# Flow phase: PSUM layout of the per-step neighbour sums, with the matmuls that fill them and the vector adds that drain them

A Trainium2 kernel in raw Bass, reviewed for correctness before it was run.

## The reference

~~~python
import numpy as np
import jax
import jax.numpy as jnp
def _softmax(x, axis=-1):
    return jax.nn.softmax(x, axis=axis)
def _gelu(x):
    return jax.nn.gelu(x, approximate=True)
def _silu(x):
    return jax.nn.silu(x)
def _sigmoid(x):
    return jax.nn.sigmoid(x)
def _layernorm(x, axis=-1, eps=1e-05):
    m = jnp.mean(x, axis=axis, keepdims=True)
    v = jnp.var(x, axis=axis, keepdims=True)
    return (x - m) / jnp.sqrt(v + eps)
def _scatter_add(tgt, idx, src, axis=0):
    return tgt.at[idx].add(src)
def _segment_sum(src, seg, n):
    return jax.ops.segment_sum(src, seg, n)
kernel_name = 'mk_gnn_ffn_d2_gnn_r8_a59c07'
def setup_inputs(seed: int=0):
    np.random.seed(seed)
    _w = jnp.asarray
    def _rec_inputs():
        import jax
        import jax.numpy as jnp
        _gk = jax.random.key(seed)
        x = -0.0003713 + 1 * jax.random.normal(jax.random.fold_in(_gk, 1), (6250, 256), jnp.float32)
        _s = jax.random.randint(jax.random.fold_in(_gk, 2), (100000,), 0, 6250, jnp.int32)
        _d = jax.random.randint(jax.random.fold_in(_gk, 3), (100000,), 0, 6250, jnp.int32)
        _loop = jnp.arange(6250, dtype=jnp.int32)
        src = jnp.concatenate([_s, _d, _loop])
        dst = jnp.concatenate([_d, _s, _loop])
        _o = jnp.argsort(dst, stable=True)
        src = src[_o]
        dst = dst[_o]
        return (x, src, dst)
    x, src, dst = _rec_inputs()
    def _L0_gnn_setup():
        import jax, jax.numpy as jnp
        import numpy as np
        N_NODES = 6250
        N_EDGES = 312500
        WIDTH = 256
        LN_EPS = 1e-05
        def gcn_conv(x, edge_index, W, b):
            n = x.shape[0]
            loops = jnp.arange(n, dtype=edge_index.dtype)
            src = jnp.concatenate([edge_index[0], loops])
            dst = jnp.concatenate([edge_index[1], loops])
            deg = jax.ops.segment_sum(jnp.ones_like(dst, dtype=x.dtype), dst, num_segments=n)
            dinv = jnp.where(deg > 0, jax.lax.rsqrt(deg), 0.0)
            norm = dinv[src] * dinv[dst]
            h = x @ W.T
            msgs = norm[:, None] * h[src]
            out = jax.ops.segment_sum(msgs, dst, num_segments=n)
            return out + b
        def layer_norm(x, gamma, beta):
            mu = jnp.mean(x, axis=-1, keepdims=True)
            var = jnp.mean(jnp.square(x - mu), axis=-1, keepdims=True)
            return (x - mu) * jax.lax.rsqrt(var + LN_EPS) * gamma + beta
        key = jax.random.key(seed)
        k1, k2, k3, k4 = jax.random.split(key, 4)
        x = jax.random.normal(k1, (N_NODES, WIDTH), dtype=jnp.float32)
        edge_index = jax.random.randint(k2, (2, N_EDGES), 0, N_NODES, dtype=jnp.int64)
        W = jax.random.normal(k3, (WIDTH, WIDTH), dtype=jnp.float32) / np.sqrt(WIDTH)
        b = jax.random.normal(k4, (WIDTH,), dtype=jnp.float32) * 0.01
        gamma = jnp.ones((WIDTH,), dtype=jnp.float32)
        beta = jnp.zeros((WIDTH,), dtype=jnp.float32)
        return {'x': x, 'edge_index': edge_index, 'W': W, 'b': b, 'gamma': gamma, 'beta': beta}
    _L0_gnn_all = _L0_gnn_setup()
    _L0_gnn_in = {k: v for k, v in _L0_gnn_all.items() if k in ('W', 'b', 'gamma', 'beta')}
    del _L0_gnn_all
    def _L0_ffn_setup():
        import jax, jax.numpy as jnp
        import numpy as np
        NUM_EXPERTS = 8
        TOP_K = 2
        B, S, D = (8, 1024, 256)
        def _moe(tokens, router_w, w1, b1, w2, b2):
            N = tokens.shape[0]
            E = router_w.shape[0]
            logits = tokens.astype(jnp.float32) @ router_w.astype(jnp.float32).T
            probs = jax.nn.softmax(logits, axis=-1)
            rw, re = jax.lax.top_k(probs, TOP_K)
            if TOP_K > 1:
                rw = rw / jnp.maximum(rw.sum(-1, keepdims=True), 1e-12)
            rw = rw.astype(tokens.dtype)
            combine = jnp.zeros((N, E), tokens.dtype).at[jnp.arange(N)[:, None], re].set(rw)
            out = tokens
            for e in range(E):
                h = jax.nn.gelu(tokens @ w1[e] + b1[e], approximate=False)
                y = h @ w2[e] + b2[e]
                out = out + combine[:, e:e + 1] * y
            return out
        key = jax.random.key(seed)
        ks = jax.random.split(key, 4)
        scale = 1.0 / np.sqrt(D).astype(np.float32)
        return {'input_embeddings': jax.random.normal(ks[0], (B, S, D), jnp.float32), 'router_w': jax.random.normal(ks[1], (NUM_EXPERTS, D), jnp.float32) * scale, 'w1': jax.random.normal(ks[2], (NUM_EXPERTS, D, D), jnp.float32) * scale, 'b1': jnp.zeros((NUM_EXPERTS, D), jnp.float32), 'w2': jax.random.normal(ks[3], (NUM_EXPERTS, D, D), jnp.float32) * scale, 'b2': jnp.zeros((NUM_EXPERTS, D), jnp.float32)}
    _L0_ffn_all = _L0_ffn_setup()
    _L0_ffn_in = {k: v for k, v in _L0_ffn_all.items() if k in ('router_w', 'w1', 'b1', 'w2', 'b2')}
    del _L0_ffn_all
    def _L1_gnn_setup():
        import jax, jax.numpy as jnp
        import numpy as np
        N, DIM, H, C, E = (6250, 256, 4, 64, 100000)
        NEG_SLOPE = 0.2
        LN_EPS = 1e-05
        key = jax.random.key(seed)
        ks = jax.random.split(key, 8)
        x = jax.random.normal(ks[0], (N, DIM), dtype=jnp.float32)
        edge_index = jax.random.randint(ks[1], (2, E), 0, N, dtype=jnp.int64)
        W = jax.random.normal(ks[2], (DIM, H * C), dtype=jnp.float32) * (1.0 / np.sqrt(DIM))
        a_src = jax.random.normal(ks[3], (H, C), dtype=jnp.float32) * (1.0 / np.sqrt(C))
        a_dst = jax.random.normal(ks[4], (H, C), dtype=jnp.float32) * (1.0 / np.sqrt(C))
        bias_gat = jnp.zeros((DIM,), dtype=jnp.float32)
        W_res = jax.random.normal(ks[5], (DIM, DIM), dtype=jnp.float32) * (1.0 / np.sqrt(DIM))
        b_res = jnp.zeros((DIM,), dtype=jnp.float32)
        gamma = jnp.ones((DIM,), dtype=jnp.float32)
        beta = jnp.zeros((DIM,), dtype=jnp.float32)
        return {'x': x, 'edge_index': edge_index, 'W': W, 'a_src': a_src, 'a_dst': a_dst, 'bias_gat': bias_gat, 'W_res': W_res, 'b_res': b_res, 'gamma': gamma, 'beta': beta}
    _L1_gnn_all = _L1_gnn_setup()
    _L1_gnn_in = {k: v for k, v in _L1_gnn_all.items() if k in ('W', 'a_src', 'a_dst', 'bias_gat', 'W_res', 'b_res', 'gamma', 'beta')}
    del _L1_gnn_all
    def _L1_ffn_setup():
        import math
        import jax, jax.numpy as jnp
        import numpy as np
        CAPACITY_FACTOR = 1.25
        key = jax.random.key(seed)
        ks = jax.random.split(key, 5)
        B, L, D, F, E = (8, 1024, 256, 1024, 8)
        h = jax.random.normal(ks[0], (B, L, D), dtype=jnp.float32)
        gate_w = jax.random.normal(ks[1], (D, E), dtype=jnp.float32) * 0.02
        gate_b = jnp.zeros((E,), dtype=jnp.float32)
        w1 = jax.random.normal(ks[2], (E, D, F), dtype=jnp.float32) * (1.0 / math.sqrt(D))
        b1 = jnp.zeros((E, F), dtype=jnp.float32)
        w2 = jax.random.normal(ks[3], (E, F, D), dtype=jnp.float32) * (1.0 / math.sqrt(F))
        b2 = jnp.zeros((E, D), dtype=jnp.float32)
        return {'h': h, 'gate_w': gate_w, 'gate_b': gate_b, 'w1': w1, 'b1': b1, 'w2': w2, 'b2': b2}
    _L1_ffn_all = _L1_ffn_setup()
    _L1_ffn_in = {k: v for k, v in _L1_ffn_all.items() if k in ('gate_w', 'gate_b', 'w1', 'b1', 'w2', 'b2')}
    del _L1_ffn_all
    return {'x': x, 'src': src, 'dst': dst, 'L0_gnn_W': _L0_gnn_in['W'], 'L0_gnn_b': _L0_gnn_in['b'], 'L0_gnn_gamma': _L0_gnn_in['gamma'], 'L0_gnn_beta': _L0_gnn_in['beta'], 'L0_ffn_router_w': _L0_ffn_in['router_w'], 'L0_ffn_w1': _L0_ffn_in['w1'], 'L0_ffn_b1': _L0_ffn_in['b1'], 'L0_ffn_w2': _L0_ffn_in['w2'], 'L0_ffn_b2': _L0_ffn_in['b2'], 'L1_gnn_W': _L1_gnn_in['W'], 'L1_gnn_a_src': _L1_gnn_in['a_src'], 'L1_gnn_a_dst': _L1_gnn_in['a_dst'], 'L1_gnn_bias_gat': _L1_gnn_in['bias_gat'], 'L1_gnn_W_res': _L1_gnn_in['W_res'], 'L1_gnn_b_res': _L1_gnn_in['b_res'], 'L1_gnn_gamma': _L1_gnn_in['gamma'], 'L1_gnn_beta': _L1_gnn_in['beta'], 'L1_ffn_gate_w': _L1_ffn_in['gate_w'], 'L1_ffn_gate_b': _L1_ffn_in['gate_b'], 'L1_ffn_w1': _L1_ffn_in['w1'], 'L1_ffn_b1': _L1_ffn_in['b1'], 'L1_ffn_w2': _L1_ffn_in['w2'], 'L1_ffn_b2': _L1_ffn_in['b2']}
def reference(x, src, dst, L0_gnn_W, L0_gnn_b, L0_gnn_gamma, L0_gnn_beta, L0_ffn_router_w, L0_ffn_w1, L0_ffn_b1, L0_ffn_w2, L0_ffn_b2, L1_gnn_W, L1_gnn_a_src, L1_gnn_a_dst, L1_gnn_bias_gat, L1_gnn_W_res, L1_gnn_b_res, L1_gnn_gamma, L1_gnn_beta, L1_ffn_gate_w, L1_ffn_gate_b, L1_ffn_w1, L1_ffn_b1, L1_ffn_w2, L1_ffn_b2):
    import jax
    import jax.numpy as jnp
    def _L0_gnn_ref(x, edge_index, W, b, gamma, beta):
        import jax, jax.numpy as jnp
        import numpy as np
        N_NODES = 6250
        N_EDGES = 312500
        WIDTH = 256
        LN_EPS = 1e-05
        def gcn_conv(x, edge_index, W, b):
            n = x.shape[0]
            loops = jnp.arange(n, dtype=edge_index.dtype)
            src = jnp.concatenate([edge_index[0], loops])
            dst = jnp.concatenate([edge_index[1], loops])
            deg = jax.ops.segment_sum(jnp.ones_like(dst, dtype=x.dtype), dst, num_segments=n)
            dinv = jnp.where(deg > 0, jax.lax.rsqrt(deg), 0.0)
            norm = dinv[src] * dinv[dst]
            h = x @ W.T
            msgs = norm[:, None] * h[src]
            out = jax.ops.segment_sum(msgs, dst, num_segments=n)
            return out + b
        def layer_norm(x, gamma, beta):
            mu = jnp.mean(x, axis=-1, keepdims=True)
            var = jnp.mean(jnp.square(x - mu), axis=-1, keepdims=True)
            return (x - mu) * jax.lax.rsqrt(var + LN_EPS) * gamma + beta
        h = gcn_conv(x, edge_index, W, b)
        h = layer_norm(h, gamma, beta)
        h = jax.nn.relu(h)
        return h
    def _L0_ffn_ref(input_embeddings, router_w, w1, b1, w2, b2):
        import jax, jax.numpy as jnp
        import numpy as np
        NUM_EXPERTS = 8
        TOP_K = 2
        B, S, D = (8, 1024, 256)
        def _moe(tokens, router_w, w1, b1, w2, b2):
            N = tokens.shape[0]
            E = router_w.shape[0]
            logits = tokens.astype(jnp.float32) @ router_w.astype(jnp.float32).T
            probs = jax.nn.softmax(logits, axis=-1)
            rw, re = jax.lax.top_k(probs, TOP_K)
            if TOP_K > 1:
                rw = rw / jnp.maximum(rw.sum(-1, keepdims=True), 1e-12)
            rw = rw.astype(tokens.dtype)
            combine = jnp.zeros((N, E), tokens.dtype).at[jnp.arange(N)[:, None], re].set(rw)
            out = tokens
            for e in range(E):
                h = jax.nn.gelu(tokens @ w1[e] + b1[e], approximate=False)
                y = h @ w2[e] + b2[e]
                out = out + combine[:, e:e + 1] * y
            return out
        b, s, d = input_embeddings.shape
        tokens = input_embeddings.reshape(b * s, d)
        return _moe(tokens, router_w, w1, b1, w2, b2).reshape(b, s, d)
    def _L1_gnn_ref(x, edge_index, W, a_src, a_dst, bias_gat, W_res, b_res, gamma, beta):
        import jax, jax.numpy as jnp
        import numpy as np
        N, DIM, H, C, E = (6250, 256, 4, 64, 100000)
        NEG_SLOPE = 0.2
        LN_EPS = 1e-05
        n = x.shape[0]
        loops = jnp.arange(n, dtype=edge_index.dtype)
        src = jnp.concatenate([edge_index[0], loops])
        dst = jnp.concatenate([edge_index[1], loops])
        h = (x @ W).reshape(n, H, C)
        al_src = jnp.einsum('nhc,hc->nh', h, a_src)
        al_dst = jnp.einsum('nhc,hc->nh', h, a_dst)
        e = jax.nn.leaky_relu(al_src[src] + al_dst[dst], NEG_SLOPE)
        emax = jax.ops.segment_max(e, dst, num_segments=n)
        ee = jnp.exp(e - emax[dst])
        denom = jax.ops.segment_sum(ee, dst, num_segments=n)
        alpha = ee / (denom[dst] + 1e-16)
        msg = h[src] * alpha[:, :, None]
        out = jax.ops.segment_sum(msg, dst, num_segments=n)
        out = out.reshape(n, H * C) + bias_gat
        y = out + x @ W_res + b_res
        mu = jnp.mean(y, axis=-1, keepdims=True)
        var = jnp.mean((y - mu) ** 2, axis=-1, keepdims=True)
        return gamma * (y - mu) * jax.lax.rsqrt(var + LN_EPS) + beta
    def _L1_ffn_ref(h, gate_w, gate_b, w1, b1, w2, b2):
        import math
        import jax, jax.numpy as jnp
        import numpy as np
        CAPACITY_FACTOR = 1.25
        B, L, D = h.shape
        E = gate_w.shape[1]
        T = B * L
        C = max(1, math.ceil(CAPACITY_FACTOR * T / E))
        x = h.reshape(T, D)
        logits = x @ gate_w + gate_b
        probs = jax.nn.softmax(logits, axis=-1)
        idx = jnp.argmax(probs, axis=-1)
        prb = jnp.take_along_axis(probs, idx[:, None], axis=1)[:, 0]
        one_hot = jax.nn.one_hot(idx, E, dtype=jnp.float32)
        pos = (jnp.cumsum(one_hot, axis=0) * one_hot).sum(-1).astype(jnp.int32) - 1
        kept = pos < C
        pos_safe = jnp.where(kept, pos, C)
        buf = jnp.zeros((E, C, D), dtype=h.dtype).at[idx, pos_safe].set(x, mode='drop')
        hmid = jax.nn.relu(jnp.einsum('ecd,edf->ecf', buf, w1) + b1[:, None, :])
        ybuf = jnp.einsum('ecf,efd->ecd', hmid, w2) + b2[:, None, :]
        pos_g = jnp.minimum(pos, C - 1)
        y_tok = ybuf[idx, pos_g] * (prb * kept)[:, None]
        y = y_tok.reshape(B, L, D)
        y = jnp.nan_to_num(y, nan=0.0, posinf=10000.0, neginf=-10000.0)
        return y
    edge_index = jnp.stack([src, dst])
    x = x + _L0_gnn_ref(_layernorm(x, axis=-1), edge_index, L0_gnn_W, L0_gnn_b, L0_gnn_gamma, L0_gnn_beta)
    x = x + _L0_ffn_ref(_layernorm(x, axis=-1)[None], L0_ffn_router_w, L0_ffn_w1, L0_ffn_b1, L0_ffn_w2, L0_ffn_b2)[0]
    x = x + _L1_gnn_ref(_layernorm(x, axis=-1), edge_index, L1_gnn_W, L1_gnn_a_src, L1_gnn_a_dst, L1_gnn_bias_gat, L1_gnn_W_res, L1_gnn_b_res, L1_gnn_gamma, L1_gnn_beta)
    x = x + _L1_ffn_ref(_layernorm(x, axis=-1)[None], L1_ffn_gate_w, L1_ffn_gate_b, L1_ffn_w1, L1_ffn_b1, L1_ffn_w2, L1_ffn_b2)[0]
    return x
_drawn_inputs = setup_inputs
def setup_inputs(seed=0):
    import zlib
    import numpy as np
    out = dict(_drawn_inputs(seed))
    spreads = {'L0_gnn_gamma': (1.0, 0.2),
     'L0_gnn_beta': (0.0, 0.1),
     'L0_ffn_b1': (0.0, 0.338),
     'L0_ffn_b2': (0.0, 0.1),
     'L1_gnn_bias_gat': (0.0, 0.1),
     'L1_gnn_b_res': (0.0, 0.1),
     'L1_gnn_gamma': (1.0, 0.2),
     'L1_gnn_beta': (0.0, 0.1),
     'L1_ffn_gate_b': (0.0, 0.268),
     'L1_ffn_b1': (0.0, 0.8),
     'L1_ffn_b2': (0.0, 0.8)}
    factors = {}
    for name, (base, spread) in spreads.items():
        noise = np.random.default_rng([zlib.crc32(name.encode()), seed]).standard_normal(out[name].shape)
        drawn = base * np.exp(spread * noise) if base else spread * noise
        out[name] = jnp.asarray(drawn.astype(out[name].dtype))
    for name, factor in factors.items():
        out[name] = (out[name] * factor).astype(out[name].dtype)
    return out
~~~

## The kernel before

This version passed the check below.

Parts that the change does not touch are left out, as marked.

~~~python
from contextlib import ExitStack
import concourse.bass as bass
from concourse import mybir
ALU = mybir.AluOpType
ACT = mybir.ActivationFunctionType
AX_X = mybir.AxisListType.X
F32 = mybir.dt.float32
BF16 = mybir.dt.bfloat16
I32 = mybir.dt.int32
U32 = mybir.dt.uint32
P = 128
NODES = 6250
D = 256
KC = D // P
NB = -(-NODES // P)
TAIL = NODES - (NB - 1) * P
EDGES = 206250
T = 2
GROUP = T * P
NG = -(-EDGES // GROUP)
NGP = NG + 1
HCH = 16
ECOLS = -(-EDGES // (P * HCH)) * HCH
PAD_DST = 8191
STEPS = NG + NB - 1
W = 16
SPW = W // T
NW = -(-STEPS // SPW)
STEPS4 = NW * SPW
SQ = -(-STEPS4 // P)
BANK = 512
H = 4
C = D // H
HW_ = C + 1
RW = H * HW_
RA = RW + H
WH = W * H
MASK = 3 * P + 2
LN_EPS = 1e-5
E = 8
NEG = -1.0e38
F = 1024
CAP = -(-5 * NODES // (4 * E))
PITCH = -(-CAP // P) * P
# ... lines 45 to 100 left out
def memory(nc, ctx, phase, spent=None):
    def sb(name, shape, dt=F32):
        return ctx.enter_context(nc.sbuf_tensor(f"{phase}_{name}", shape, dt))
    def ps(name, width):
        return ctx.enter_context(nc.psum_tensor(f"{phase}_{name}", [P, 512], F32))[:, 0:width]
    def sem(name):
        made = ctx.enter_context(nc.semaphore(f"{phase}_{name}"))
        if spent is not None:
            spent.append(made)
        return made
    return sb, ps, sem
def start_phase(nc, a, g):
    with ExitStack() as ctx:
        sb, ps, sem = memory(nc, ctx, "start", g["spent"])
        SET = 7
        SETS = NB // SET
        EDGES_AT = (1, 3, 5)
        LAST = NGP - (SQ - 1) * P
# ... lines 119 to 181 left out
        with ExitStack() as counted:
            deg_rows = [counted.enter_context(nc.sbuf_tensor(f"start_deg_rows{k}", [P, SET, GROUP + 1], I32)) for k in range(2)]
        iota_i = deg_rows[0][:, :, :].rearrange("p s e -> p (s e)")[:, 0:SQ * P]
        DEEP = 6
        parts = [sb(f"parts{k}", [P, 3, D], BF16) for k in range(DEEP)]
        step_ps = [ps(f"step_ps{k}", 512)[0:1, :] for k in range(2)]
        small_ps = ps("small_ps", 512)
        blk_ps = small_ps[:, 0:2 * SQ].rearrange("p (q n) -> p q n", n=2)
        groups_ps = small_ps[:, 28:29]
# ... lines 191 to 199 left out
        reach_ps = small_ps[:, 32:32 + 2 * NB]
        edge_ps = ps("edge_ps", T * P).rearrange("p (t e) -> p t e", t=T)
        xt_ps = [ps(f"xt_ps{k}", 512).rearrange("p (c n) -> p c n", c=KC) for k in range(2)]
        row_ps = [ps(f"row_ps{k}", D) for k in range(2)]
        own = sem("own")
        iotas = sem("iotas")
# ... lines 206 to 476 left out
        def _(act):
# ... lines 478 to 500 left out
            def scaled(i):
                at_least(act, rows_out[i % DEEP], 16 * (i // DEEP))
                rows = tile_at(g["acc"], i, RA)[:, 0:D]
                s.activation(parts[i % DEEP][:, 0, :], rows, ACT.Copy, scale=g["dinv"][:, i:i + 1])
                s.activation(rows, rows, ACT.Copy, scale=g["dinv"][:, i:i + 1]).then_inc(high_ready, 1)
            act.wait_ge(w_turned, 1)
            s.copy(w_t[:, :, :], xt_ps[0][:, :, :]).then_inc(w_ready, 1)
# ... lines 508 to 529 left out
        def _(pe):
# ... lines 531 to 558 left out
            def turn(i):
# ... lines 560 to 563 left out
                ins.then_inc(xn_turned, 1)
            def rows(i):
                pe.wait_ge(xn_t_ready, i + 1)
                at_least(pe, rows_kept, i - 1)
# ... lines 568 to 579 left out
            for i in range(NB + 1):
                if i < NB:
                    turn(i)
                if i:
                    rows(i - 1)
                m, at = divmod(i, SET)
                if at in EDGES_AT and m < SQ:
                    turn_edges(3 * m + EDGES_AT.index(at))
            pe.wait_ge(reach_ready, 1)
            reach_flat, next_flat = (r[:, :, :].rearrange("p n b -> p (n b)") for r in (reach, reach_next))
            t.matmul(reach_ps[:, :], step_back[:, :], reach_flat, start=True, stop=False)
            t.matmul(reach_ps[:, :], corner[:, :], next_flat, start=False, stop=True).then_inc(degrees, 1)
            pe.wait_ge(degrees, 4)
            t.matmul(dinv_t_ps[:, :], degree[:, :], g["ident"][:, :], start=True, stop=True).then_inc(degrees, 1)
# ... lines 594 to 607 left out
def flow_phase(nc, a, g):
    with ExitStack() as ctx:
        sb, ps, sem = memory(nc, ctx, "flow")
        RING = 14
        AHEAD = 7
        LAP = 70
        STARTS = (0, 18, 35, 53)
        PER = 4
        NA = RW + H
        LAPS = STEPS // LAP
        assert LAP % RING == 0 and LAP % (2 * AHEAD) == 0 and STARTS[2] * 2 == LAP
        assert all((LAP * q + at) * NB >= STEPS * (PER * q + c) for q in range(LAPS + 1) for c, at in enumerate(STARTS))
        assert LAPS * PER == NB - 1 and STEPS - LAPS * LAP <= STARTS[1]
        index = g["edges"][0]
        rows = [sb(f"rows{k}", [P, T, 3 * D], BF16) for k in range(RING)]
        onehot = [sb(f"onehot{k}", [P, AHEAD * T, P], BF16) for k in range(2)]
        w1 = sb("w1", [P, E, KC, D])
        w2 = sb("w2", [P, E, KC, D])
# ... lines 626 to 629 left out
        router = sb("router", [P, KC, E])
        bias = sb("bias", [P, D])
        gamma = sb("gamma", [P, D])
        beta = sb("beta", [P, D])
        node = sb("node", [P, D])
        x_blk = [sb(f"x_blk{k}", [P, D]) for k in range(PER)]
        stats = sb("stats", [P, 3, 6])
        mv = sb("mv", [P, 3, 2])
        root = sb("root", [P, 3])
        rstd = sb("rstd", [P, 3])
        xn = sb("xn", [P, D])
        xn_t = [sb(f"xn_t{k}", [P, KC, P]) for k in range(2)]
        down = sb("down", [P, E])
        lg = sb("lg", [P, E])
        ex = sb("ex", [P, E])
        pr = sb("pr", [P, E])
        first = sb("first", [P, E])
        second = sb("second", [P, E])
        rest = sb("rest", [P, E])
        eq = sb("eq", [P, E])
        s1 = sb("s1", [P, 8])
        comb = [sb(f"comb{k}", [P, E]) for k in range(2)]
        comb_t = sb("comb_t", [E, P])
        hid = [sb(f"hid{k}", [P, KC, P]) for k in range(2)]
        w_in = sb("w_in", [P, KC, D])
        w_res = sb("w_res", [P, KC, D])
        w_aug = sb("w_aug", [P, KC, NA])
        a_src = sb("a_src", [P, D])
        a_dst = sb("a_dst", [P, D])
        prod = sb("prod", [P, KC, D])
        res_bias = sb("res_bias", [P, D])
        res_bias2 = sb("res_bias2", [P, D])
        next_beta = sb("next_beta", [P, D])
        xn2 = sb("xn2", [P, D])
        xn2_t = sb("xn2_t", [P, KC, P])
        row = [sb(f"row{k}", [P, RW]) for k in range(2)]
        res = [sb(f"res{k}", [P, D]) for k in range(2)]
        left = sb("left", [P, NB, H])
        iota_ps = ps("iota_ps", P)
        sum_ps = [ps(f"sum_ps{k}", D) for k in range(2)]
        front_ps = ps("front_ps", 512)
        turn_ps = front_ps[:, 0:D].rearrange("p (c n) -> p c n", c=KC)
        logit_ps = front_ps[:, D:D + E]
        combt_ps = front_ps[:, D + P:D + 2 * P]
        hid_ps = [ps(f"hid_ps{k}", D).rearrange("p (c n) -> p c n", c=KC) for k in range(2)]
        y_ps = [ps(f"y_ps{k}", NA) for k in range(2)]
        own = sem("own")
        rows_in = [sem(f"rows_in{k}") for k in range(RING)]
        onehot_ready = sem("onehot_ready")
        summed = sem("summed")
        added = sem("added")
        loaded = sem("loaded")
        turned_w = sem("turned_w")
        weights_ready = sem("weights_ready")
        aug_ready = sem("aug_ready")
        x_loaded = [sem(f"x_loaded{k}") for k in range(PER)]
        x_out = [sem(f"x_out{k}") for k in range(2)]
        rows_out = [sem(f"rows_out{k}") for k in range(2)]
        var_ready = [sem(f"var_ready{k}") for k in range(3)]
        root_ready = [sem(f"root_ready{k}") for k in range(3)]
        xn_ready = sem("xn_ready")
        xn_turned = sem("xn_turned")
        xn_t_ready = sem("xn_t_ready")
        logits_ready = sem("logits_ready")
        lg_ready = sem("lg_ready")
        exp_ready = sem("exp_ready")
        comb_ready = sem("comb_ready")
        comb_turned = sem("comb_turned")
        comb_t_ready = sem("comb_t_ready")
        hid_ready = sem("hid_ready")
        gelu_ready = sem("gelu_ready")
        y_ready = sem("y_ready")
        y_added = sem("y_added")
        xn2_ready = sem("xn2_ready")
        xn2_turned = sem("xn2_turned")
        xn2_t_ready = sem("xn2_t_ready")
        products_ready = sem("products_ready")
        rows_ready = sem("rows_ready")
        res_ready = sem("res_ready")
        block = ctx.enter_context(nc.Block())
        NY = E + 1
        NLOAD = 15
        def quarters(j):
            for c in range(PER):
                at = STARTS[c]
                yield c, at, (STARTS + (LAP,))[c + 1] - at, j * PER + c - 1
        def has(n, stage):
            return not isinstance(n, int) or 0 <= n - stage < NB
        def laps(eng, lap):
            lap(0)
# ... lines 720 to 723 left out
        def _(pool):
            for n in range(STEPS):
                at_least(pool, summed, n - RING + 1)
                for t in range(T):
                    nc.gpsimd.indirect_dma_start(
                        out=rows[n % RING][:, t, :], out_offset=None, in_=g["table0"][:, :],
                        in_offset=bass.IndirectOffsetOnAxis(ap=index[:, n * T + t:n * T + t + 1], axis=0)
                        ).then_inc(rows_in[n % RING], 16)
            pool.wait_ge(xn_ready, NB)
            nc.gpsimd.memset(g["acc"][:, :], 0.0)
        @block.sync
        def _(sp):
            with nc.allow_non_contiguous_dma(reason="rows broadcast"):
                for t, src in ((b1_in[:, :], a["L0_ffn_b1"].rearrange("e (c p) -> (e c) p", p=P)),
                               (router_in[:, :], a["L0_ffn_router_w"]),
# ... lines 739 to 753 left out
                sp.sem_clear(used)
            def load(n, c):
                k = (c + PER) % PER
                at = row_of(nc, sp, g, n)
                if has(n, PER):
                    sp.wait_ge(x_out[k % 2], (n - k % 2) * 8 - 16)
                sp.dma_start(x_blk[k][:, :], a["x"][bass.ds(at, P), :]).then_inc(x_loaded[k], 16)
            def store(b, c):
                k = (c + PER) % PER
                at = row_of(nc, sp, g, b)
                sp.wait_ge(rows_ready, b + 1)
                sp.dma_start(g["table1"][bass.ds(at, P), :], row[k % 2][:, :]).then_inc(rows_out[k % 2], 16)
                sp.wait_ge(res_ready, b + 1)
                sp.dma_start(g["x_mid"][bass.ds(at, P), :], x_blk[k][:, :]).then_inc(x_out[k % 2], 16)
                sp.dma_start(g["residual"][bass.ds(at, P), :], res[k % 2][:, :]).then_inc(rows_out[k % 2], 16)
            def lap(j):
                for c, _, _, n in quarters(j):
                    if has(n + 1, 0):
                        load(n + 1, c)
                    if has(n, 2):
                        store(n - 2, c - 3)
            laps(sp, lap)
            for k in range(2):
                count = (NB + 1 - k) // 2
                sp.wait_ge(x_out[k], 16 * count)
                sp.wait_ge(rows_out[k], 32 * count)
        @block.vector
        def _(dve):
            v = nc.vector
            ch = Chain(dve, own)
            def onehots(w, k):
                at_least(dve, summed, (w - 1) * AHEAD)
                dst = tile_at(g["edges"][1], w, AHEAD * T).unsqueeze(2).broadcast_to([P, AHEAD * T, P])
                v.tensor_tensor(onehot[k][:, :, :], iota_ps[:, :].unsqueeze(1).broadcast_to([P, AHEAD * T, P]), dst,
                                ALU.is_equal).then_inc(onehot_ready, 1)
            def add(step, i, at):
                into = g["acc"][:, bass.ds(at, D)]
                dve.wait_ge(summed, step + 1)
                at_least(dve, added, step)
                v.tensor_tensor(into, sum_ps[i % 2][:, :], into, ALU.add).then_inc(added, 1)
            def prepare_weights():
                dve.wait_ge(loaded, 16 * NLOAD)
                v.tensor_scalar(down[:, :], g["iota"][:, 0:E], -1.0, float(E), ALU.mult, ALU.add)
                heads = w_aug[:, :, 0:RW].rearrange("p c (h n) -> p c h n", n=HW_)
                for c in range(KC):
                    v.tensor_copy(heads[:, c, :, 0:C], w_in[:, c, :].rearrange("p (h n) -> p h n", h=H))
                    v.tensor_tensor(prod[:, c, :], w_in[:, c, :], a_src[:, :], ALU.mult)
                dve.drain()
                for c in range(KC):
                    v.reduce_sum(heads[:, c, :, C:HW_], prod[:, c, :].rearrange("p (h n) -> p h n", h=H), AX_X)
                dve.drain()
                for c in range(KC):
                    v.tensor_tensor(prod[:, c, :], w_in[:, c, :], a_dst[:, :], ALU.mult)
                v.tensor_tensor(res_bias[:, :], res_bias[:, :], res_bias2[:, :], ALU.add)
                dve.drain()
                for c in range(KC):
                    ins = v.reduce_sum(w_aug[:, c, RW:NA], prod[:, c, :].rearrange("p (h n) -> p h n", h=H), AX_X)
                ins.then_inc(aug_ready, 1)
            def norm_stats(which, src):
                v.bn_stats(stats[:, which, :], src)
                dve.drain()
                v.bn_aggr(mv[:, which, :], stats[:, which, :]).then_inc(var_ready[which], 1)
            def rooted(which, n):
                dve.wait_ge(root_ready[which], n + 1)
                ch.link(v.reciprocal(rstd[:, which:which + 1], root[:, which:which + 1]))
            def from_sums(n):
                ch.link(v.scalar_tensor_tensor(node[:, :], tile_at(g["acc"], n, RA)[:, 0:D], g["dinv"][:, bass.ds(n, 1)],
                                               bias[:, :], ALU.mult, ALU.add))
                norm_stats(0, node[:, :])
            def normed(n):
                rooted(0, n)
                ch.link(v.tensor_scalar(node[:, :], node[:, :], mv[:, 0, 0:1], rstd[:, 0:1], ALU.subtract, ALU.mult))
                ch.link(v.tensor_tensor(node[:, :], node[:, :], gamma[:, :], ALU.mult))
                ch.note(v.tensor_tensor(node[:, :], node[:, :], beta[:, :], ALU.add))
            def joined(n, k):
                ch.settle()
                dve.wait_ge(x_loaded[k], (n - k) * (16 // PER) + 16)
                ch.link(v.scalar_tensor_tensor(node[:, :], node[:, :], 0.0, x_blk[k][:, :], ALU.max, ALU.add))
                norm_stats(1, node[:, :])
# ... lines 833 to 917 left out
            def lap(j):
# ... lines 919 to 921 left out
                for c, at, length, n in quarters(j):
                    for s in range(length):
                        i = at + s
                        step = j * LAP + i
                        if whole or step < STEPS:
                            if i % AHEAD == 0:
                                starts = starts_of(nc, dve, g, step, AHEAD, 0)
                                if whole or step + AHEAD < STEPS:
                                    onehots(j * (LAP // AHEAD) + (i // AHEAD + 1), (i // AHEAD + 1) % 2)
                            add(step, i, starts[i % AHEAD])
                        if isinstance(j, int) and j == 0 and c == 0 and s == 6:
                            prepare_weights()
# ... lines 934 to 943 left out
            dst = g["state"][:, :].rearrange("p (b two h) -> p b two h", two=2, h=H)[:, :, 0, :]
            part = [g["dst_parts"][:, :].rearrange("p (b n h) -> p b n h", n=3, h=H)[:, :, n, :] for n in range(3)]
            ch.link(v.tensor_copy(part[0], dst))
            ch.link(v.tensor_tensor(left[:, :, :], dst, part[0], ALU.subtract))
            ch.link(v.tensor_copy(part[1], left[:, :, :]))
            v.tensor_tensor(part[2], left[:, :, :], part[1], ALU.subtract)
        @block.scalar
        def _(act):
# ... lines 952 to 994 left out
                        take_root(2, n - 2)
                    if f:
                        take_root(0, n)
                    if x:
                        gelu(n - 1, 0)
                        gelu(n - 1, 1)
                    if t:
                        turned2(n - 2)
                    if f:
                        take_root(1, n)
                    if t:
                        table_row(n - 2, kt)
                    if x:
                        gelu(n - 1, 2)
                    if f:
                        turned(n, kf)
                    if x:
                        gelu(n - 1, 3)
                    if f:
                        exps(n)
                    if x:
                        for e in range(4, 7):
                            gelu(n - 1, e)
                    if f:
                        comb_copy(n)
                    if x:
                        gelu(n - 1, 7)
            take_weights()
            laps(act, lap)
        @block.tensor
        def _(pe):
            t = nc.tensor
            def sums(j, i):
                step = j * LAP + i
                pe.wait_ge(rows_in[i % RING], j * (LAP // RING * 16 * T) + (i // RING + 1) * (16 * T))
                if i % AHEAD == 0:
                    pe.wait_ge(onehot_ready, j * (LAP // AHEAD) + (i // AHEAD + 1))
                at_least(pe, added, step - 1)
                for u in range(T):
                    for part in range(3):
                        ins = t.matmul(sum_ps[i % 2][:, :], onehot[i // AHEAD % 2][:, i % AHEAD * T + u, :],
                                       rows[i % RING][:, u, part * D:(part + 1) * D],
                                       start=(u == 0 and part == 0), stop=(u == T - 1 and part == 2))
                ins.then_inc(summed, 1)
            def turn_weights():
                pe.wait_ge(loaded, 16 * NLOAD)
                t.transpose(turn_ps[:, 0, 0:E * KC], b1_in[:, :], g["ident"][0:E * KC, 0:E * KC])
                for c in range(KC):
                    ins = t.transpose(turn_ps[:, 1, c * E:(c + 1) * E], router_in[:, c * P:(c + 1) * P], g["ident"][0:E, 0:E])
                ins.then_inc(turned_w, 1)
                pe.wait_ge(weights_ready, 1)
            def turn(n):
                pe.wait_ge(xn_ready, n + 1)
                at_least(pe, comb_t_ready, n)
                if has(n, 2):
                    pe.wait_ge(xn2_t_ready, n - 1)
                for c in range(KC):
                    ins = t.transpose(turn_ps[:, c, :], xn[:, c * P:(c + 1) * P], g["ident"][:, :])
                ins.then_inc(xn_turned, 1)
            def logits(n, k):
                pe.wait_ge(xn_t_ready, n + 1)
                for c in range(KC):
                    ins = t.matmul(logit_ps[:, :], xn_t[k % 2][:, c, :], router[:, c, :], start=(c == 0), stop=(c == KC - 1))
                ins.then_inc(logits_ready, 1)
            def comb_turn(n, k):
                pe.wait_ge(comb_ready, n + 1)
                t.transpose(combt_ps[0:E, :], comb[k % 2][:, :], g["ident"][:, :]).then_inc(comb_turned, 1)
            def bias_y(n):
                pe.wait_ge(comb_t_ready, n + 1)
                at_least(pe, rows_ready, n)
                at_least(pe, y_added, n * NY)
                t.matmul(y_ps[0][:, 0:D], comb_t[:, :], b2[:, :], start=True, stop=True).then_inc(y_ready, 1)
            def up(n, k, e):
                at_least(pe, gelu_ready, n * E + e - 1)
                for f in range(KC):
                    for c in range(KC):
                        ins = t.matmul(hid_ps[e % 2][:, f, :], w1[:, e, c, f * P:(f + 1) * P], xn_t[k % 2][:, c, :],
                                       start=(c == 0), stop=(c == KC - 1))
                ins.then_inc(hid_ready, 1)
            def down_(n, e):
                pe.wait_ge(gelu_ready, n * E + (e + 1))
                if e == 0:
# ... lines 1077 to 1096 left out
            UPS = {0: 0, 1: 1, 3: 2, 7: 3, 9: 4, 11: 5, 12: 6, 14: 7}
            DOWNS = {5: 0, 6: 1, 8: 2, 10: 3, 12: 4, 13: 5, 15: 6, 16: 7}
# ... lines 1099 to 1128 left out
def gat_steps_phase(nc, a, g):
    with ExitStack() as ctx:
        sb, ps, sem = memory(nc, ctx, "gat_steps")
        RING = 4
        BANKS = 3
        TICKS = 3
        STAGES = 9
        Q = 4
        QT = W // Q
        index = g["edges"][0]
        rows = [sb(f"rows{k}", [P, W, RA]) for k in range(RING)]
        onehot = [sb(f"onehot{k}", [P, W, P]) for k in range(2)]
        onehot_t = sb("onehot_t", [P, W * P], BF16)
        drow = [sb(f"drow{k}", [P, W * P], BF16) for k in range(2)]
# ... lines 1143 to 1187 left out
        gate_b = sb("gate_b", [P, E])
        front_ps = ps("front_ps", D + E)
        xt_ps = front_ps[:, 0:D].rearrange("p (c n) -> p c n", c=KC)
        logit_ps = front_ps[:, D:D + E]
        lanes_ps = ps("lanes_ps", P + 2 * WH + 2)
        turn_ps, ends_ps = lanes_ps[:, 0:P], lanes_ps[:, P:P + 2 * WH + 2]
        terms_ps = ps("terms_ps", W * 3 * H + WH + H)
        dst_ps = terms_ps[:, 0:W * 3 * H].rearrange("p (t n h) -> p t n h", n=3, h=H)
        back_ps = terms_ps[:, W * 3 * H:W * 3 * H + WH].rearrange("p (h t) -> p t h", h=H)
        fade_ps = terms_ps[:, W * 3 * H + WH:W * 3 * H + WH + H]
        weight_ps = ps("weight_ps", WH).rearrange("p (t h) -> p t h", h=H)
        iota_ps = ps("iota_ps", P + 1)
        sum_ps = [ps(f"sum_ps{k}", RA) for k in range(BANKS)]
        own = sem("own")
        rows_in = [sem(f"rows_in{k}") for k in range(RING)]
        flags_in = [sem(f"flags_in{k}") for k in range(2)]
        onehot_t_ready = sem("onehot_t_ready")
# ... lines 1205 to 1222 left out
        summed = sem("summed")
        added = sem("added")
        gates_in = sem("gates_in")
        fetched = sem("fetched")
# ... lines 1227 to 1244 left out
        def scores_of(k):
            return headed(rows[k][:, :, 0:RW])[:, :, :, C]
        def done_by(k):
            return -(-STEPS * (k + 1) // NB)
# ... lines 1249 to 1257 left out
        LAST_TICK = begins(NB - 1) + STAGES
        @block.gpsimd
        def _(pool):
            for n in range(STEPS * T):
                w, t = divmod(n, W)
                if w >= RING and t % T == 0:
                    pool.wait_ge(summed, n // T - RING * SPW + 1)
                nc.gpsimd.indirect_dma_start(
                    out=rows[w % RING][:, t, 0:RW], out_offset=None, in_=g["table1"][:, :],
                    in_offset=bass.IndirectOffsetOnAxis(ap=index[:, n:n + 1], axis=0)).then_inc(rows_in[w % RING], 16)
        @block.sync
        def _(sp):
# ... lines 1270 to 1278 left out
            def fetch(k):
                at = row_of(nc, sp, g, k)
                at_least(sp, var_ready[1], k)
                for into, arr in ((self_row, "table1"), (res, "residual"), (x_mid, "x_mid")):
                    sp.dma_start(into[:, :], g[arr][bass.ds(at, P), :]).then_inc(fetched, 16)
            def store(k):
                at = row_of(nc, sp, g, k)
# ... lines 1286 to 1310 left out
        def _(dve):
# ... lines 1312 to 1350 left out
            def onehots(w, k):
                at_least(dve, summed, (w - 1) * SPW)
                dst = tile_at(g["edges"][1], w, W).unsqueeze(2).broadcast_to([P, W, P])
                v.tensor_tensor(onehot[k][:, :, :], iota_ps[:, 0:P].unsqueeze(1).broadcast_to([P, W, P]), dst,
                                ALU.is_equal).then_inc(onehot_ready, 1)
            def edges(w, k, r):
# ... lines 1357 to 1360 left out
                last = tile_at(g["edges"][2], w, W).unsqueeze(2).broadcast_to([P, W, H])
                v.tensor_tensor(rows[r][:, :, RW:RA], back_ps[:, :, :], last, ALU.mult)
                ch.need(n1)
                n1 = ch.mark(v.tensor_tensor(z1[:, :, :], dst_term[:, :, :], src, ALU.add))
# ... lines 1365 to 1378 left out
            def weigh(w, r, q):
                dve.wait_ge(weights_ready, w + 1)
                assert weighs(w, q) and tiles_of(w) >= (q + 1) * QT
                tiles = slice(q * QT, (q + 1) * QT)
                msg = headed(rows[r][:, tiles, 0:RW])[:, :, :, 0:C]
                v.tensor_tensor(msg, msg, weight_ps[:, tiles, :].unsqueeze(3).broadcast_to([P, QT, H, C]),
                                ALU.mult).then_inc(weighed, 1)
            def fold(w, k, at):
                into = g["acc"][:, bass.ds(at, RW)].rearrange("p (h n) -> p h n", n=HW_)
                dve.wait_ge(fade_ready, w + 1)
                at_least(dve, added, w * SPW)
                ch.link(v.tensor_tensor(into, into, fade[k][:, :].unsqueeze(2).broadcast_to([P, H, HW_]), ALU.mult))
            def add(w, s, at):
                into = g["acc"][:, bass.ds(at, RA)]
                dve.wait_ge(summed, w * SPW + s + 1)
                at_least(dve, added, w * SPW + s)
                v.tensor_tensor(into, sum_ps[(w * SPW + s) % BANKS][:, :], into, ALU.add).then_inc(added, 1)
            acc = g["acc"][:, :].rearrange("p (b w) -> p b w", w=RA)
            state = g["state"][:, :].rearrange("p (b two h) -> p b two h", two=2, h=H)
            def maxima(k):
                at_least(dve, added, done_by(k))
                ch.link(v.tensor_tensor(far[0][:, :], acc[:, k, RW:RA], state[:, k, 0, :], ALU.add))
                ch.link(v.scalar_tensor_tensor(far[1][:, :], far[0][:, :], 0.2, far[0][:, :], ALU.mult, ALU.max))
# ... lines 1402 to 1450 left out
            def slot(w, more=True):
                n, k, r = w + 1, (w + 1) % 2, (w + 1) % RING
                u, rw = w, w % RING
                at = starts_of(nc, dve, g, w * SPW, SPW, 0)
                def adds(q):
# ... lines 1456 to 1498 left out
        def _(act):
# ... lines 1500 to 1515 left out
            def weigh(w, r, q):
                act.wait_ge(weights_ready, w + 1)
                for t in range(q * QT, (q + 1) * QT):
                    for h in range(H):
                        msg = headed(rows[r][:, :, 0:RW])[:, t, h, :]
                        ins = s.activation(msg[:, 0:C], msg[:, 0:C], ACT.Copy, scale=msg[:, C:C + 1])
                ins.then_inc(act_weighed, 1)
# ... lines 1523 to 1559 left out
            def slot(w, more):
                n, k, r = w + 1, (w + 1) % 2, (w + 1) % RING
                if more:
                    scores(n, k, r, n // RING + 1)
                weigh(w, w % RING, 1)
                if weighs(w, 3):
                    weigh(w, w % RING, 3)
                tick(w * TICKS)
                tick(w * TICKS + 1)
# ... lines 1569 to 1584 left out
        def _(pe):
# ... lines 1586 to 1619 left out
            def spread_fade(w, k):
                pe.wait_ge(fade_arg_ready, w + 1)
                pe.wait_ge(onehot_ready, w + 1)
                at_least(pe, fade_ready, w)
                t.matmul(fade_ps[:, :], onehot[k][0:1, 0, :], fade_arg[:, :], start=True, stop=True).then_inc(fade_spread, 1)
            def sums(w, k, r, s):
                at_least(pe, added, w * SPW + s - (BANKS - 1))
                for i in range(s * T, (s + 1) * T):
                    if i % (2 * QT) == 0:
                        pe.wait_ge(weighed, w * (Q // 2) + i // (2 * QT) + 1)
                    elif i % QT == 0:
                        pe.wait_ge(act_weighed, w * (Q // 2) + i // (2 * QT) + 1)
                    ins = t.matmul(sum_ps[(w * SPW + s) % BANKS][:, :], onehot[k][:, i, :], rows[r][:, i, :],
                                   start=(i == s * T), stop=(i == s * T + T - 1))
                ins.then_inc(summed, 1)
# ... lines 1635 to 1651 left out
            def slot(w, more):
                n, k = w + 1, (w + 1) % 2
                kw, rw = w % 2, w % RING
                def quarter(q):
                    for s in range(q * SPW // Q, (q + 1) * SPW // Q):
# ... lines 1657 to 1686 left out
def expert_phase(nc, a, g, out):
    with ExitStack() as ctx:
        sb, ps, sem = memory(nc, ctx, "expert")
        NT = -(-CAP // P)
        FC = F // P
        CELLS = E * NT
        CHUNK = 7
        R = 4
        HALVES = (slice(0, NT * P // 2), slice(NT * P // 2, CAP))
# ... lines 1696 to 1733 left out
        fill = [sb(f"fill{n}", [P, D]) for n in range(3)]
        before_ps = ps("before_ps", NB * E)
        late_ps = ps("late_ps", 512)
        total_ps, slots_ps = late_ps[0:NB, 2 * CELLS:2 * CELLS + E], late_ps[:, 0:2 * CELLS]
        xt_ps = [ps(f"xt_ps{k}", 512).rearrange("p (t n) -> p t n", n=P) for k in range(2)]
        hid_ps = [ps(f"hid_ps{k}", 512) for k in range(2)]
        y_ps = [ps(f"y_ps{k}", D) for k in range(2)]
        own = sem("own")
        shifted = sem("shifted")
# ... lines 1743 to 1768 left out
        NX = 2 * KC
        NU = 2 * FC
        fill_values = (1.0e4, -1.0e4, 0.0)
        FMAX = 3.4028234663852886e38
# ... lines 1773 to 1790 left out
        def _(pool):
# ... lines 1792 to 1810 left out
            for e in range(E):
                for t in range(NT):
                    pool.wait_ge(y_ready, e * NT + t + 1)
                    nc.gpsimd.indirect_dma_start(
                        out=out[:, :], in_=y[t % R][:, :], in_offset=None,
                        out_offset=bass.IndirectOffsetOnAxis(ap=out_id[:, e * NT + t:e * NT + t + 1], axis=0),
                        bounds_check=NODES - 1, oob_is_err=False).then_inc(y_out[t % R], 16)
                if e + 2 < E:
                    fetch(e + 2)
# ... lines 1820 to 1913 left out
        def _(act):
# ... lines 1915 to 1919 left out
            act.wait_ge(b1_ready, 1)
            def rows(e, n):
                q, c = divmod(n, KC)
                act.wait_ge(rows_turned, e * NX + n + 1)
# ... lines 1924 to 1933 left out
            for e in range(E):
                for n in range(KC):
                    rows(e, n)
                if e:
                    for n in range(KC, NX):
                        rows(e, n)
                for u in range(FC):
                    relu(e, u)
                if e == 0:
                    for n in range(KC, NX):
                        rows(e, n)
                for u in range(FC, NU):
                    relu(e, u)
        @block.tensor
        def _(pe):
# ... lines 1949 to 1954 left out
            ins.then_inc(totalled, 1)
            t.matmul(before_ps[:, :], g["upper"][:, :], pick[:, :, :].rearrange("p b e -> p (b e)"), start=True, stop=False)
            pe.wait_ge(ahead_ready, 1)
            t.matmul(before_ps[:, :], g["ones"][0:NB, :], ahead[:, :, :].rearrange("k b e -> k (b e)"), start=False,
                     stop=True).then_inc(counted, 1)
            for b in range(NB):
# ... lines 1961 to 2005 left out
def program(nc, a, out):
    with ExitStack() as whole:
        def sb(name, shape, dt=F32, ctx=whole):
            return ctx.enter_context(nc.sbuf_tensor(name, shape, dt))
        g = {"table0": nc.dram_tensor("table0", [NB * P, 3 * D], BF16).ap(),
             "table1": nc.dram_tensor("table1", [NB * P, RW], F32).ap(),
             "residual": nc.dram_tensor("residual", [NB * P, D], F32).ap(),
             "x_mid": nc.dram_tensor("x_mid", [NB * P, D], F32).ap(),
             "masks": nc.dram_tensor("masks", [SQ * P * T, MASK], BF16).ap(),
             "drow": nc.dram_tensor("drow", [SQ * P, GROUP], BF16).ap(),
             "ends": nc.dram_tensor("ends", [2, 1 + SQ * P * T], F32).ap(),
             "flags": nc.dram_tensor("flags", [NW, 4 * H * W], F32).ap(),
             "ends_x": nc.dram_tensor("ends_x", [NB * P, 2 * D], F32).ap(),
# ... lines 2019 to 2022 left out
             "row_fetches": [whole.enter_context(nc.semaphore(name)) for name in ("edges_in", "deg_in0", "deg_in1")], }
        def x_tile(name, ctx):
            g["x"] = ctx.enter_context(nc.sbuf_tensor(name, [P, NB, D], F32, side="right"))
# ... lines 2026 to 2043 left out
INS = ["x", "src", "dst",
# ... lines 2045 to 2049 left out
def kernel(**inputs):
# ... lines 2051 to 2055 left out
    for name in INS:
# ... lines 2057 to 2059 left out
        if name in ("src", "dst"):
            if name == "dst":
                flat = _np.concatenate([v, _np.full(P * ECOLS - EDGES, PAD_DST, v.dtype)]).reshape(P, ECOLS)
                arrays["in_dst_flat"] = flat
                aps["dst_flat"] = nc.dram_tensor("in_dst_flat", flat.shape, mybir.dt.from_np(flat.dtype), kind="ExternalInput").ap()
            pad = _np.full(NGP * GROUP - EDGES, PAD_DST if name == "dst" else 0, v.dtype)
            v = _np.concatenate([v, pad]).reshape(NGP, GROUP)
        if name == "dst":
            rows = _np.concatenate([v, _np.append(v[1:, 0], v.dtype.type(PAD_DST))[:, None]], axis=1)
            arrays["in_dst_rows"] = _np.ascontiguousarray(rows)
            aps["dst_rows"] = nc.dram_tensor("in_dst_rows", rows.shape, mybir.dt.from_np(rows.dtype), kind="ExternalInput").ap()
# ... lines 2071 to 2073 left out
        aps[name] = nc.dram_tensor(f"in_{name}", v.shape, mybir.dt.from_np(v.dtype), kind="ExternalInput").ap()
    out = nc.dram_tensor("out_0", (NODES, D), F32, kind="ExternalOutput").ap()
# ... lines 2076 to 2079 left out
~~~

## The change

Each step sums gathered rows, held as three bf16 parts, through a one-hot matmul. The change issues one 512-column matmul over the first two parts and one 256-column matmul over the third, so each tile of edges takes two matmuls instead of three. The accumulator widens to a full PSUM bank: the left half holds parts 0 and 2, the right half part 1. VectorE then adds both halves into `acc`, with a new semaphore `half_added` ordering the two adds.

~~~diff
--- before.py
+++ after.py
@@ -665,9 +665,9 @@
         row = [sb(f"row{k}", [P, RW]) for k in range(2)]
         res = [sb(f"res{k}", [P, D]) for k in range(2)]
         left = sb("left", [P, NB, H])
         iota_ps = ps("iota_ps", P)
-        sum_ps = [ps(f"sum_ps{k}", D) for k in range(2)]
+        sum_ps = [ps(f"sum_ps{k}", 2 * D) for k in range(2)]
         front_ps = ps("front_ps", 512)
         turn_ps = front_ps[:, 0:D].rearrange("p (c n) -> p c n", c=KC)
         logit_ps = front_ps[:, D:D + E]
         combt_ps = front_ps[:, D + P:D + 2 * P]
@@ -676,8 +676,9 @@
         own = sem("own")
         rows_in = [sem(f"rows_in{k}") for k in range(RING)]
         onehot_ready = sem("onehot_ready")
         summed = sem("summed")
+        half_added = sem("half_added")
         added = sem("added")
         loaded = sem("loaded")
         turned_w = sem("turned_w")
         weights_ready = sem("weights_ready")
@@ -789,9 +790,11 @@
             def add(step, i, at):
                 into = g["acc"][:, bass.ds(at, D)]
                 dve.wait_ge(summed, step + 1)
                 at_least(dve, added, step)
-                v.tensor_tensor(into, sum_ps[i % 2][:, :], into, ALU.add).then_inc(added, 1)
+                v.tensor_tensor(into, sum_ps[i % 2][:, 0:D], into, ALU.add).then_inc(half_added, 1)
+                dve.wait_ge(half_added, step + 1)
+                v.tensor_tensor(into, sum_ps[i % 2][:, D:2 * D], into, ALU.add).then_inc(added, 1)
             def prepare_weights():
                 dve.wait_ge(loaded, 16 * NLOAD)
                 v.tensor_scalar(down[:, :], g["iota"][:, 0:E], -1.0, float(E), ALU.mult, ALU.add)
                 heads = w_aug[:, :, 0:RW].rearrange("p c (h n) -> p c h n", n=HW_)
@@ -1030,12 +1033,11 @@
                 if i % AHEAD == 0:
                     pe.wait_ge(onehot_ready, j * (LAP // AHEAD) + (i // AHEAD + 1))
                 at_least(pe, added, step - 1)
                 for u in range(T):
-                    for part in range(3):
-                        ins = t.matmul(sum_ps[i % 2][:, :], onehot[i // AHEAD % 2][:, i % AHEAD * T + u, :],
-                                       rows[i % RING][:, u, part * D:(part + 1) * D],
-                                       start=(u == 0 and part == 0), stop=(u == T - 1 and part == 2))
+                    picks = onehot[i // AHEAD % 2][:, i % AHEAD * T + u, :]
+                    t.matmul(sum_ps[i % 2][:, :], picks, rows[i % RING][:, u, 0:2 * D], start=(u == 0), stop=False)
+                    ins = t.matmul(sum_ps[i % 2][:, 0:D], picks, rows[i % RING][:, u, 2 * D:3 * D], start=False, stop=(u == T - 1))
                 ins.then_inc(summed, 1)
             def turn_weights():
                 pe.wait_ge(loaded, 16 * NLOAD)
                 t.transpose(turn_ps[:, 0, 0:E * KC], b1_in[:, :], g["ident"][0:E * KC, 0:E * KC])
~~~

## The check

The check is the build for the chip, then a run in the instruction-level simulator with its race detector on. The run must end, and the outputs must be finite and agree with the reference within bounds. The ways it can end:

A. it passes
B. a data race: two accesses to the same memory (SBUF, PSUM or DRAM) that nothing orders, a PSUM bank conflict among them
C. a semaphore race: a wait that different increments can meet, or an increment or clear that is not ordered with a wait and can change what the wait sees
D. deadlock or hang: instructions wait on each other for ever, whether the build finds the cycle, the simulator stops, or the run times out
E. NaN or inf turns up in an output or on the way
F. wrong values: finite, but they differ from the reference by more than the check allows
G. a read of memory that was never written or still holds another tile's data, or an access out of bounds
H. the build refuses the kernel: no space, an operand or instruction that the hardware rules do not allow, or a check of the builder such as low-precision accumulation
I. the chip stops the program with an error

## The review, before the run

**PSUM space.** `ps` always allocates `[P, 512]` F32 and only slices it, so `ps(f"sum_ps{k}", 2 * D)` costs no further bank. The phase holds iota 1, sum 2, front 1, hid 2 and y 2, which is 8 banks. The wide output is 512 fp32, exactly one bank, and the moving operand `rows[i % RING][:, u, 0:2 * D]` is 512 contiguous bf16. Both sit at the limit that the Trainium skill's "PSUM — Partial Sum Buffer" gives, without crossing it.

**Accumulation bits.** Per step and bank the order is:
- u=0 wide, `start=True`: clears the bank's bits, then overwrites and sets all 512 columns.
- u=0 narrow, `start=False`: adds into 0:D, whose bits are set.
- u=1 wide, `start=False`: adds everywhere.
- u=1 narrow: adds into 0:D.

The left half becomes part0+part2 and the right half part1, over both tiles. Every column is written before it is read. The only `start=True` in the bank is the first matmul, so no later start wipes a partial sum.

**Stop flag.** `stop=(u == T - 1)` is set only on the narrow matmul. Columns D:2D never see a stop of their own, and VectorE reads them. The same skill page says the last-matmul flag has no observable effect on the chip. A checker that tracked open groups per element could object; one that tracks the zero region would see the group closed. This place deserves the least trust.

**PE against VectorE on `sum_ps`.** PE at step s waits `at_least(pe, added, step - 1)`, so step s-2, the last user of that bank, must be finished. `added` is now raised by the second add only. That add sits behind `dve.wait_ge(half_added, step + 1)`, so `added` covers the first half's read as well. LAP is 70, even, so `i % 2` keeps step parity across laps. PE never writes the bank VectorE is reading.

**VectorE against PE.** `summed` is raised by the last narrow matmul. The right half's last writer is the wide matmul just before it, and PE completes matmuls in program order. The code already relies on this in `turn`, where one increment covers transposes to different columns.

**`acc` read-modify-write.** Add 1 waits for `added >= step`. Add 2 rereads the same `into` after `half_added >= step + 1`. The next step waits for `added >= step + 1`. Each same-engine read-after-write therefore has a semaphore; program order is not trusted. Later readers of `acc` keyed on `added` see both halves.

**Counts.** NG = 806 and NB = 49, so STEPS = 854: twelve laps of 70 and 14 more. Both `half_added` and `added` rise once per step. Before step s's first add, `half_added` is exactly s, so only that add can meet the wait for s+1. Nothing clears it within the phase, and its wait uses the same `step + 1` expression as `summed`. It adds no cycle, since it waits on an instruction already issued on the same queue.

**Rows and one-hots.** The ring refill waits on `summed`, which still follows the last read of the row slot. The slices 0:2D and 2D:3D cover all three parts. `picks` is the index expression used before.

**Operand rules.** Each `tensor_tensor` has one PSUM input and one SBUF input. The output is fp32 in SBUF.

**Numerics.** Products and PSUM sums remain fp32. One extra fp32 rounding per step enters `acc`, roughly 17 more per node block. A routing near-tie could flip, but such a gap would have to be around 1e-6, which is unlikely to matter.

**Semaphore supply.** The phase grows from 55 to 56 semaphores. The `spent` list suggests later phases take start's cleared ones again. One more should fit, though the allocator is not visible.

Chances: A 0.74, B 0.03, C 0.02, D 0.02, E 0.01, F 0.06, G 0.03, H 0.08, I 0.01.

Forecast: A

## The result

The version passed the check. It also gave the right result on a Trainium2 chip.

## Which parts matter

Each of these was run through the same check:

- the change without its part at lines 793 to 793 (from `v.tensor_tensor(into, sum_ps[i % 2][:, :], into, ALU.add).then_inc(add`) of the kernel before: was refused by the build ("AssertionError: tensor_tensor free size mismatch: AP[0] has 256 elements per partition, AP[1] has 512 elements per partition /   line 943, in _: laps(dve, lap) /   line 720, in laps: lap(0)")
- the change without its part at lines 1034 to 1037 (from `for part in range(3):`) of the kernel before: was refused by the build ("AssertionError: matmul output free dimension mismatch: expected 256 (rhs free dimension), but got 512 /   line 1131, in _: laps(pe, lap) /   line 720, in laps: lap(0)")

## Why

**The bank's written-bits.** Per step the bank gets four matmuls. Only the first carries a start: `start=(u == 0)` on the wide one.

- The wide matmul at u=0 clears the bank's bits and writes all 512 columns.
- The narrow one, with `start=False`, adds into columns 0:D, whose bits are now set.
- The wide and narrow matmuls at u=1 add again.

Columns 0:D end as part 0 plus part 2, and D:2D as part 1, over both tiles.

The nearest slip is to give the narrow matmul `start=(u == 0)` too. It would overwrite part 0 of the first tile in 0:D. Because the clear covers the whole bank, it would also drop the bits of D:2D. The u=1 wide matmul would then overwrite part 1 of the first tile. On the chip the values would be finite and wrong (not run).

**The stop flag.** Columns D:2D are written only by matmuls with `stop=False`, yet VectorE reads them. The pass shows that the build and the simulator accept a group closed by a narrower matmul in the same bank, and the chip's result was right.

**Reuse of the bank.** PE at step s waits `at_least(pe, added, step - 1)`, so step s-2, the last user of `sum_ps[i % 2]`, has finished. LAP = 70 is even, so parity holds across laps. `added` rises only on the second add, which stands behind `dve.wait_ge(half_added, step + 1)`, so it covers both reads. Had `then_inc(added, 1)` stayed on the first add, PE could have written the bank while the right half was still being read (not run).

**When VectorE may read.** `ins.then_inc(summed, 1)` sits on the last narrow matmul. The last writer of the right half is the wide matmul before it, and matmuls complete in program order.

**The two adds into `acc`.** The second add reads what the first wrote, on the same engine. The Trainium skill's "VectorE: DVE Perf Modes" says that the pipeline flush between two such instructions does not make this safe. The semaphore `half_added` does. It rises once per step, so before step s it stands at s, and only this step's first add can bring it to s+1. Over 854 steps (806 + 49 - 1) it needs no clear within the phase. Without the wait the second add could read an old `into` and lose half a sum (not run).

**Space and shapes.** `ps` always took `[P, 512]`, so the phase still uses 8 banks: 1 + 2 + 1 + 2 + 2. The wide output fills one bank exactly.

**The runs with a part left out.** Both were refused over shapes. With the old single add, the build reports "AP[0] has 256 elements per partition, AP[1] has 512 elements per partition". With the old loop of three matmuls it reports "expected 256 (rhs free dimension), but got 512". They show that, with the wider `sum_ps` slice in place, neither the old add nor the old matmul loop builds as it was written. They do not test the waits, since the build stopped first.

**What is not settled.** No version that got past the build removes `half_added`, moves `added`, or changes a start flag, so the need for each rests on reading. The extra rounding per step stayed within the bounds, but by what margin is not shown. Nor is it shown whether the change is faster: a step has four matmuls where it had six, and two vector adds where it had one.

## On a chip

A simulator pass leaves open whether the chip's own written-bits treat the mixed-width group alike, since by the Trainium skill's "PSUM — Partial Sum Buffer" the chip raises no error when a start clears another group's bits and only a comparison with a reference shows it. Here a chip run did give the right result; that every wrongly ordered access would have shown in that run rests on nothing shown.

## The review in hindsight

The forecast was right. Two steps decided it. The first walked the four matmuls and found that "The only `start=True` in the bank is the first matmul, so no later start wipes a partial sum." The second followed `added` through the split add: "`added` covers the first half's read as well."

The review put its largest doubt on the stop flag, that a checker "could object" because D:2D never sees a stop of its own, and gave refusal by the build 0.08. The pass shows that this was no obstacle. The doubt was fair, because the checker's bookkeeping of open groups is not in the kernel's code. The semaphore supply and the numerics were left as likely rather than proved, and the run closed both in the code's favour.

## What to carry to other kernels

When matmuls of different widths accumulate into one PSUM bank over the same partitions, write out for each column range which matmul sets, adds or overwrites, and check that in each round of accumulation only the first of them carries a start. When one drain instruction becomes two on the same engine, move the release of the bank to the last of them. If both update the same SBUF bytes, put a semaphore between them, since program order on VectorE does not make the second read safe.
